# A change to a kernel

A Trainium2 kernel in raw Bass. Each change is traced through the code before it is run; then its result is given, and at the end why.

## The inputs

From the reference program:

~~~python
kernel_name = 'mk_adj_resnorm_d4_adj_r2_772e1b'
~~~

The reference program's inputs, by name, type and shape:

~~~text
x: float32 [2048, 256]
adj: int32 [2048, 2048]
L0_gnn_W_self: float32 [256, 256]
L0_gnn_b_self: float32 [256]
L0_gnn_W_nb: float32 [256, 256]
L0_gnn_b_nb: float32 [256]
L0_gnn_W_comb: float32 [512, 256]
L0_gnn_b_comb: float32 [256]
L1_gnn_in_W: float32 [256, 256]
L1_gnn_in_b: float32 [256]
L1_gnn_out_W: float32 [256, 256]
L1_gnn_out_b: float32 [256]
L1_gnn_r_W: float32 [256, 768]
L1_gnn_r_b: float32 [256]
L1_gnn_z_W: float32 [256, 768]
L1_gnn_z_b: float32 [256]
L1_gnn_h_W: float32 [256, 768]
L1_gnn_h_b: float32 [256]
L1_gnn_o1_W: float32 [256, 256]
L1_gnn_o1_b: float32 [256]
L1_gnn_o2_W: float32 [256, 256]
L1_gnn_o2_b: float32 [256]
L2_gnn_x2: float32 [2048, 256]
L2_gnn_v: float32 [2048, 256]
L3_gnn_W1: float32 [128, 256]
L3_gnn_w2: float32 [128]
L3_gnn_b2: float32 [1]
L3_gnn_w3: float32 [128]
L3_gnn_b3: float32 [1]
~~~

## The kernel

This version passes the check below. Parts that the changes do not touch are left out, as marked.

~~~python
from contextlib import ExitStack
import concourse.bass as bass
from concourse import mybir
P = 128
F32 = mybir.dt.float32
F32R = mybir.dt.float32r
BF16 = mybir.dt.bfloat16
F16 = mybir.dt.float16
I32 = mybir.dt.int32
F8 = mybir.dt.float8e4
ALU = mybir.AluOpType
ACT = mybir.ActivationFunctionType
AX = mybir.AxisListType
N = 2048
D = 256
T = N // P
FT = D // P
CH = 512
C = N // CH
TC = CH // P
STEPS = 5
HEADS = 8
HD = D // HEADS
EPS = 1e-5
NEG_INIT = -3.4e38
FINISH = 2
RING = 4
def program(nc, a, out):
    ctx = ExitStack()
    with ctx:
        def sem(name):
            return ctx.enter_context(nc.semaphore(name))
        def sb(name, shape, dt, scope=ctx):
            return scope.enter_context(nc.sbuf_tensor(name, shape, dt))
        x1_dram = nc.dram_tensor("x1_rows_scratch", [N, D], F32, kind="Internal").ap()
        ps = ctx.enter_context(nc.psum_tensor("ps", [P, 8, 512], F32))
        identf = sb("identf", [P, P], F32)
# ... lines 38 to 42 left out
        TURN = [6, 7, 1, 2, 3, 6, 7, 4]
# ... lines 44 to 50 left out
        first = ExitStack()
# ... lines 52 to 64 left out
        TT = sb("TT", [P, FT, CH], F32, fin)
# ... lines 66 to 68 left out
        SX = sb("SX", [P, 2, FT, CH], F32R, graph)
        RX = sb("RX", [P, 2, FT, CH], F32R, graph)
# ... lines 71 to 99 left out
        RT = sb("RT", [P, 2 * FT, gates], F32, prep)
        prep.close()
        U = sb("U", [P, 2, 2 * FT, CH], F32R, l1)
# ... lines 103 to 106 left out
        PT = sb("PT", [P, 2, 4, CH], F32, l2)
        before = ExitStack()
# ... lines 109 to 117 left out
        qst = sb("qst", [P, 2, HEADS, P], F32R, l2)
        qstk = sb("qstk", [P, HEADS, 4, HD], F32R, l2)
        oT2 = sb("oT2", [P, P], F32, l2)
# ... lines 121 to 230 left out
        s_qhi = sem("s_qhi")
        s_qlo = sem("s_qlo")
        s_qT = sem("s_qT")
        s_qout = [sem(f"s_qout{b}") for b in range(2)]
        s_score = sem("s_score")
        s_masked = sem("s_masked")
        s_neg = sem("s_neg")
        s_exp = sem("s_exp")
        s_T = sem("s_T")
        s_PT = {"act": sem("s_PT_act"), "dve": sem("s_PT_dve")}
        s_pv = sem("s_pv")
        s_o = sem("s_o")
        s_oT = sem("s_oT")
        s_att = sem("s_att")
        s_var2 = sem("s_var2")
        s_std2 = sem("s_std2")
# ... lines 247 to 257 left out
        s_l3 = sem("s_l3")
        s_neg3 = sem("s_neg3")
        s_exp3 = sem("s_exp3")
        s_T3 = sem("s_T3")
        s_T3_out = sem("s_T3_out")
        s_val = sem("s_val")
        s_val_out = sem("s_val_out")
        s_var3 = sem("s_var3")
        s_std3 = sem("s_std3")
        s_y3 = sem("s_y3")
        s_out = sem("s_out")
        s_dve = sem("s_dve")
        s_act = sem("s_act")
        x_rows = a["x"].rearrange("(t p) d -> p t d", p=P)
        adj_rows = a["adj"].rearrange("(t p) n -> t p n", p=P)
        x1_rows = x1_dram.rearrange("(t p) d -> p t d", p=P)
        W0_BITS = 6
        GROUPS = 2 * T
        TAKER = ["dve" if b % 4 == 3 else "act" for b in range(T)]
        TAKEN = {who: TAKER.count(who) for who in ("act", "dve")}
        def wait_block_taken(eng, g, b):
            who = TAKER[b]
            eng.wait_ge(s_PT[who], TAKEN[who] * g + TAKER[:b + 1].count(who))
        def take_block(eng, copy, g, b, has_before):
            eng.wait_ge(s_T, T * g + b + 1)
            q = b // 4
            if has_before or q >= 2:
                eng.wait_ge(s_pv, 4 * g + q - 1)
            copy(PT[:, q % 2, b % 4, :], ps[:, 4 + b % 2, :]).then_inc(s_PT[TAKER[b]], 1)
        def layer2(eng, slot):
            for gamma in range(4):
                for j in range(4):
                    slot(gamma // 2, gamma, gamma, j, gamma >= 1, gamma >= 2, True, True)
            with eng.Fori(1, T // 2 - 1) as i:
                for gamma in range(4):
                    for j in range(4):
                        slot(2 * i + gamma // 2, 4 * i + gamma, gamma, j, True, True, True, True)
            for gamma in range(4):
                for j in range(4):
                    slot(T - 2 + gamma // 2, GROUPS - 4 + gamma, gamma, j, True, True, True, gamma < 2)
            for j in range(4):
                slot(T, GROUPS, 0, j, True, True, False, False)
            for j in range(3):
                slot(T, GROUPS + 1, 1, j, False, True, False, False)
        block = ctx.enter_context(nc.Block())
        @block.gpsimd
        def _(pool):
            pool.memset(identf[:, :], 0.0).then_inc(s_const, 1)
            pool.memset(identh[:, :], 0.0).then_inc(s_const, 1)
            pool.memset(onesf[:, :], 1.0).then_inc(s_const, 1)
            pool.memset(onesh[:, :], 1.0).then_inc(s_const, 1)
            pool.memset(eps_col[:, :], EPS).then_inc(s_const, 1)
            pool.wait_ge(s_const, 5)
            for m in (identf, identh):
                pool.affine_select(out=m[:, :], in_=m[:, :], compare_op=ALU.not_equal, fill=1.0, base=0,
                                   pattern=[[-1, P]], channel_multiplier=1).then_inc(s_const, 1)
# ... lines 314 to 326 left out
            def bias_2(t, b, used):
                pool.wait_ge(s_adj2, 16 * t + 16)
                if used:
                    pool.wait_ge(s_neg, 8 * t - 8)
                pool.sem_inc(s_passed["pool"], 1)
                pool.tensor_scalar(bias2[:, b, :], adj2[:, :], 0.0, -9e15, ALU.is_le, ALU.mult).then_inc(s_bias2, 1)
            bias_2(0, 0, False)
            bias_2(1, 1, False)
            with pool.Fori(1, T // 2) as i:
                for b in range(2):
                    bias_2(2 * i + b, b, True)
            def bias_3(t, k, b, used):
                pool.wait_ge(s_adj3[b], 16 * k + 16)
                if used:
                    pool.wait_ge(s_neg3, t - 1)
                pool.sem_inc(s_passed["pool"], 1)
                pool.tensor_scalar(bias3[:, b, :], adj3[:, b, :], 0.0, -1e9, ALU.is_le, ALU.mult).then_inc(s_bias3, 1)
            bias_3(0, 0, 0, False)
            bias_3(1, 0, 1, False)
            with pool.Fori(1, T // 2) as i:
                for b in range(2):
                    bias_3(2 * i + b, i, b, True)
        @block.sync
        def _(sp):
# ... lines 351 to 353 left out
            sp.dma_start(w_raw[:, 4:8, :], a["L0_gnn_W_comb"].rearrange("(k p) d -> p k d", p=P)).then_inc(s_w0, 16)
            sp.dma_start(bcol0[:, 0:2], a["L0_gnn_b_self"].rearrange("(k p) -> p k", p=P), allow_slow_non_contiguous=True).then_inc(s_w0, 16)
            sp.dma_start(bcol0[:, 2:4], a["L0_gnn_b_nb"].rearrange("(k p) -> p k", p=P), allow_slow_non_contiguous=True).then_inc(s_w0, 16)
            sp.dma_start(bcomb[:, :], a["L0_gnn_b_comb"].rearrange("(a d) -> a d", a=1)).then_inc(s_w0, 16)
            for t in range(T):
# ... lines 359 to 371 left out
            for k, name in enumerate(("in", "out")):
                sp.dma_start(bcol1[:, 2 * k:2 * k + 2], a[f"L1_gnn_{name}_b"].rearrange("(k p) -> p k", p=P),
                             allow_slow_non_contiguous=True).then_inc(s_b1, 16)
            for k, name in enumerate(("r", "z", "h")):
                sp.dma_start(gb[:, 2 * k:2 * k + 2], a[f"L1_gnn_{name}_b"].rearrange("(k p) -> p k", p=P),
                             allow_slow_non_contiguous=True).then_inc(s_b1, 16)
            sp.wait_ge(s_state, 4 + C * STEPS)
            for k in range(2):
                sp.dma_start(oraw[:, 2 * k:2 * k + 2, :],
                             a[f"L1_gnn_o{k + 1}_W"].rearrange("(k p) d -> p k d", p=P)).then_inc(s_ow, 16)
            sp.dma_start(o1col[:, :], a["L1_gnn_o1_b"].rearrange("(k p) -> p k", p=P),
                         allow_slow_non_contiguous=True).then_inc(s_ow, 16)
            sp.dma_start(o2b[:, :], a["L1_gnn_o2_b"].rearrange("(a d) -> a d", a=1)).then_inc(s_ow, 16)
            def load_adj2(t, used):
                if used:
                    sp.wait_ge(s_bias2, t)
                sp.dma_start(adj2[:, :], adj_rows[t]).then_inc(s_adj2, 16)
# ... lines 389 to 414 left out
        def _(act):
            def copy(dst, src, **kw):
                return act.activation(dst, src, ACT.Copy, **kw)
            act.wait_ge(s_w0t, 1)
            copy(w_tr[:, 0:2, :], ps[:, 4, :]).then_inc(s_w0t_out, 1)
            act.wait_ge(s_w0t, 2)
            copy(w_tr[:, 2:4, :], ps[:, 5, :]).then_inc(s_w0t_out, 1)
            for k in range(2):
                act.wait_ge(s_w0c, k + 1)
                copy(W0[:, 2 * k:2 * k + 2, :], ps[:, k, :]).then_inc(s_w0c_out, 1)
            act.wait_ge(s_w0c, 3)
            copy(bias0[:, :], ps[:, 2, 0:D]).then_inc(s_w0c_out, 1)
            for n in range(2 * C):
                f, c = n // C, n % C
                act.wait_ge(s_xt, n + 1)
                copy(xT[:, f, c * CH:(c + 1) * CH], ps[:, 4 + n % 2, :]).then_inc(s_xt_out, 1)
            def tadj_out(t):
                for h in range(2):
                    act.wait_ge(s_tadj, 2 * t + h + 1)
                    copy(At8[:, 8 * h:8 * h + 8, t * P:(t + 1) * P],
                         ps[:, 6 + h, :].bitcast(F16).rearrange("p (b n) -> p b n", n=P),
                         saturate=False).then_inc(s_tadj_out, 1)
            def x1t_out(c):
                for f in range(FT):
                    act.wait_ge(s_x1t, FT * c + f + 1)
                    copy(xT[:, f, c * CH:(c + 1) * CH], ps[:, 4 + f, :]).then_inc(s_x1t_out, 1)
            for t in range(TC):
                tadj_out(t)
# ... lines 443 to 451 left out
            for c in range(C):
                copy(dsum[:, c * CH:(c + 1) * CH], ps[32 * c:32 * c + 8, 0, :]).then_inc(s_deg_out, 1)
            for n in range(9):
                g, kk = n // 3, n % 3
                act.wait_ge(s_gt, n + 1)
                dst = (RT[:, 2 * kk:2 * kk + 2, g * D:(g + 1) * D] if kk < 2 else Wg[:, 0, 4:6, g * D:(g + 1) * D])
                copy(dst, ps[:, 4 + n % 2, :].rearrange("p (k n) -> p k n", k=2)).then_inc(s_gt_out, 1)
            for n in range(4):
                act.wait_ge(s_wg, n + 1)
                copy(Wg[:, 0, n, :], ps[:, 2 * (n % 2):2 * (n % 2) + 2, :].rearrange("p a b -> p (a b)")[:, 0:gates])\
                    .then_inc(s_wg_out, 1)
            with act.Fori(0, STEPS) as i:
# ... lines 464 to 468 left out
                for c in range(C):
                    act.wait_ge(s_state, 4 * i + 4 + c)
                    copy(SX[:, 0, :, :], xT[:, :, c * CH:(c + 1) * CH]).then_inc(s_shi, 1)
                    for g in range(2 * FT):
                        act.wait_ge(s_prod, 16 * i + 4 * c + g + 1)
                        act.activation(U[:, 0, g, :], ps[:, g, :], ACT.Copy, scale=1.0 / 2048).then_inc(s_U, 1)
                    for j in range(2 * FT):
                        act.wait_ge(s_gate, 24 * i + 6 * c + j + 1)
                        act.activation(gz[:, j, :], ps[:, 4 + j, :], ACT.Sigmoid, bias=gb[:, j:j + 1])\
                            .then_inc(s_r if j < 2 else s_z, 1)
                        if j == 1:
                            act.wait_ge(s_rs, 8 * i + 2 * c + 1)
                            copy(RX[:, 0, :, :], gz[:, 0:2, :]).then_inc(s_rhi, 1)
                    act.wait_ge(s_gate, 24 * i + 6 * c + 6)
                    for f in range(FT):
                        act.activation(gz[:, f, :], ps[:, 4 + f, :], ACT.Tanh, bias=gb[:, 4 + f:5 + f]).then_inc(s_h, 1)
            for k in range(2):
                act.wait_ge(s_ot, k + 1)
                copy(oT[:, 2 * k:2 * k + 2, :], ps[:, k, :].rearrange("p (k n) -> p k n", k=2)).then_inc(s_ot_out, 1)
            act.wait_ge(s_ot, 3)
            copy(bias1[:, :], ps[:, 2, 0:D]).then_inc(s_ot_out, 1)
            for c in range(C):
                if c >= 1:
# ... lines 492 to 494 left out
                    act.activation(TT[:, g, :], ps[:, 4 + g, :], ACT.Tanh, bias=o1col[:, g:g + 1]).then_inc(s_o1_out, 1)
            act.wait_ge(s_var1, 1)
            act.activation(rstd[:, :], mv[:, :, 1], ACT.Sqrt, bias=eps_col[:, 0:1]).then_inc(s_std1, 1)
            for t in range(T):
                b = t % 2
                act.wait_ge(s_kin[b], 16 * (t // 2 + 1))
                if t >= 2:
                    act.wait_ge(s_kt, 2 * (t - 1))
                for r in (0, 2):
                    copy(kstk[:, b, :, r, :], kin[:, b, :].rearrange("p (h d) -> p h d", h=HEADS)).then_inc(s_khi, 1)
                act.wait_ge(s_kt, 2 * t + 1)
                copy(kst[:, 0:4, t * P:(t + 1) * P], ps[:, 4, :].rearrange("p (h n) -> p h n", h=4))\
                    .then_inc(s_kout[0], 1)
            SCALE = float(HD) ** -0.5
            def q_hi(t):
                for r in (0, 1):
                    act.activation(qstk[:, :, r, :], xr[:, t, :].rearrange("p (h d) -> p h d", h=HEADS), ACT.Copy,
                                   scale=SCALE).then_inc(s_qhi, 1)
            def q_out(t, b):
                act.wait_ge(s_qT, 2 * t + 1)
                copy(qst[:, b, 0:4, :], ps[:, 7, :].rearrange("p (h n) -> p h n", h=4)).then_inc(s_qout[0], 1)
            act.wait_ge(s_x2, T)
            q_hi(0)
            q_out(0, 0)
            def slot(t, g, gamma, j, has1, has2, front, more):
                hh, n = gamma % 2, 4 * g + j
                ring = 4 * gamma + j
                if has2 and j == 1:
                    act.wait_ge(s_pv, 4 * g - 4)
                    copy(oT2[:, :], ps[:, 6, 0:P]).then_inc(s_o, 1)
                if more and hh == 1 and j == 0:
                    q_hi(t + 1)
                if more and hh == 1 and j == 3:
                    q_out(t + 1, (gamma // 2 + 1) % 2)
                if has1:
                    for b in range(4 * j, 4 * j + 4):
                        if TAKER[b] == "act":
                            take_block(act, copy, g - 1, b, has2)
                if front:
                    act.wait_ge(s_neg, n + 1)
                    act.activation(prob[:, 4 * hh + j, :], prob[:, 4 * hh + j, :], ACT.Exp, bias=neg2[:, ring:ring + 1],
                                   accum_out=rsum2[:, ring:ring + 1]).then_inc(s_exp, 1)
            layer2(act, slot)
            act.wait_ge(s_var2, 1)
            act.activation(rstd[:, :], mv[:, :, 1], ACT.Sqrt, bias=eps_col[:, 0:1]).then_inc(s_std2, 1)
            act.wait_ge(s_u, 1)
            copy(u23[:, :, :], ps[:, 0, 0:4].rearrange("p (f k) -> p f k", f=FT)).then_inc(s_u_out, 1)
            copy(bc23[:, :], ps[:, 0, 4:6]).then_inc(s_u_out, 1)
            act.wait_ge(s_u_out, 2)
            for n in range(FT * C):
                f, c = n % FT, n // FT
                act.wait_ge(s_x3t, n + 1)
                copy(x3T[:, f, c * CH:(c + 1) * CH], ps[:, 4 + n % 2, :]).then_inc(s_x3t_out, 1)
            for c in range(C):
                act.wait_ge(s_f, c + 2)
                act.activation(f2[:, c * CH:(c + 1) * CH], ps[:, 2 + c % 2, :], ACT.Identity, bias=bc23[:, 1:2])\
                    .then_inc(s_f_out, 1)
            def tile3(t, b, first):
                act.wait_ge(s_neg3, t + 1)
                act.activation(coef[:, b, :], coef[:, b, :], ACT.Exp, bias=neg3[:, b:b + 1],
                               accum_out=rsum3[:, b:b + 1]).then_inc(s_exp3, 1)
                for c in range(C):
                    act.wait_ge(s_T3, C * t + c + 1)
                    copy(coefT[:, b, c * CH:(c + 1) * CH], ps[:, 2 + c, :]).then_inc(s_T3_out, 1)
            with act.Fori(0, T // 2) as i:
                for b in range(2):
                    tile3(2 * i + b, b, False)
            act.wait_ge(s_var3, 1)
            act.activation(rstd[:, :], mv[:, :, 1], ACT.Sqrt, bias=eps_col[:, 0:1]).then_inc(s_std3, 1)
        @block.tensor
        def _(pe):
            pe.wait_ge(s_const, 7)
            pe.wait_ge(s_w0, 16 * W0_BITS)
            for k in range(2):
                for i in range(2):
                    for j in range(2):
                        mm = pe.transpose(ps[:, 4 + k, j * D + i * P:j * D + (i + 1) * P],
                                          w_raw[:, 2 * k + i, j * P:(j + 1) * P], identf[:, :])
                mm.then_inc(s_w0t, 1)
            for k in range(2):
# ... lines 575 to 581 left out
            for j in range(4):
                pe.matmul(ps[:, 2, 0:D], bstat[:, j, :], w_raw[:, 4 + j, :], start=(j == 0), stop=False)
            pe.matmul(ps[:, 2, 0:D], onesf[0:1, :], bcomb[:, :], start=False, stop=True).then_inc(s_w0c, 1)
            pe.wait_ge(s_x, 16)
            for n in range(2 * C):
                f, c = n // C, n % C
                if n < 2:
                    pe.wait_ge(s_w0t_out, n + 1)
                else:
                    pe.wait_ge(s_xt_out, n - 1)
                for q in range(TC):
                    mm = pe.transpose(ps[:, 4 + n % 2, q * P:(q + 1) * P],
                                      x32[:, c * TC + q, f * P:(f + 1) * P], identf[:, :])
                mm.then_inc(s_xt, 1)
            def transpose_adj(t):
                pe.wait_ge(s_cast, t + 1)
                for h in range(2):
                    if t >= 1:
                        pe.wait_ge(s_tadj_out, 2 * t - 1 + h)
                    bank = ps[:, 6 + h, :].bitcast(F16)
                    for b in range(8):
                        m = 8 * h + b
                        mm = pe.transpose(bank[:, b * P:(b + 1) * P], a16[:, t % TC, m * P:(m + 1) * P], identh[:, :])
                    mm.then_inc(s_tadj, 1)
            def aggregate(c):
# ... lines 607 to 636 left out
            def transpose_x1(c):
                pe.wait_ge(s_x1, TC * (c + 1))
                for f in range(FT):
                    if c >= 1:
                        pe.wait_ge(s_x1t_out, FT * (c - 1) + f + 1)
                    for q in range(TC):
                        mm = pe.transpose(ps[:, 4 + f, q * P:(q + 1) * P], y0[:, q, f * P:(f + 1) * P], identf[:, :])
                    mm.then_inc(s_x1t, 1)
# ... lines 645 to 700 left out
            def turn(i, p):
                pe.wait_ge(s_state, 4 * i + p // 2 + 1)
                if p in (5, 6):
                    pe.wait_ge(s_rows, 8 * i + p - 4)
                for t in range(2):
                    for f in range(FT):
                        n = 2 * p + t
                        mm = pe.transpose(ps[:, TURN[p], t * D + f * P:t * D + (f + 1) * P],
                                          xT[:, f, n * P:(n + 1) * P], identf[:, :])
                mm.then_inc(s_turn, 1)
            with pe.Fori(0, STEPS) as i:
# ... lines 712 to 714 left out
                for c in range(C):
                    moving = [At8, At8, A8, A8]
                    for g in range(2 * FT):
# ... lines 718 to 724 left out
                        for m in range(T):
# ... lines 726 to 730 left out
                            for s in range(2):
                                mm = pe.matmul(ps[:, g, :], rows16[:, m, s, f * P:(f + 1) * P],
                                               moving[g][:, m, c * CH:(c + 1) * CH], start=(m == 0 and s == 0),
                                               stop=(m == T - 1 and s == 1))
                        mm.then_inc(s_prod, 1)
                    cols = slice(c * CH, (c + 1) * CH)
                    def gate(j):
                        o, w = ps[:, 4 + j % 4, :], slice(j * P, (j + 1) * P)
                        pe.matmul(o, dw[:, w], drows[:, cols], start=True, stop=False)
                        def three(k, src, f, last=False):
                            for wp, xp in ((0, 0), (0, 1), (1, 0)):
                                mm = pe.matmul(o, Wg[:, wp, k, w], src[:, xp, f, :], start=False,
                                               stop=(last and wp == 1))
                            return mm
                        if j == 0:
                            pe.wait_ge(s_slo, 4 * i + c + 1)
# ... lines 747 to 749 left out
                        for g in range(2 * FT):
                            if j == 0:
                                pe.wait_ge(s_Ulo, 16 * i + 4 * c + g + 1)
                            mm = three(g, U, g, j < 4 and g == 3)
                        if j >= 4:
                            pe.wait_ge(s_rs, 8 * i + 2 * c + 2)
# ... lines 756 to 768 left out
            for k in range(2):
                for j in range(2):
                    for i in range(2):
                        mm = pe.transpose(ps[:, k, j * D + i * P:j * D + (i + 1) * P],
                                          oraw[:, 2 * k + i, j * P:(j + 1) * P], identf[:, :])
                mm.then_inc(s_ot, 1)
            pe.matmul(ps[:, 2, 0:D], onesf[0:1, :], o2b[:, :], start=True, stop=True).then_inc(s_ot, 1)
            pe.wait_ge(s_ot_out, 2)
            for c in range(C):
# ... lines 778 to 785 left out
                for q in range(TC):
                    n = c * TC + q
                    if n >= 2:
                        pe.wait_ge(s_y1, n - 1)
                    for k in range(FT):
                        mm = pe.matmul(ps[:, 6 + q % 2, 0:D], TT[:, k, q * P:(q + 1) * P], oT[:, 2 + k, :],
                                       start=(k == 0), stop=(k == 1))
                    mm.then_inc(s_o2, 1)
            for t in range(T):
                pe.wait_ge(s_klo, 2 * t + 2)
                for hh in range(2):
                    if t >= 1:
                        pe.wait_ge(s_kout[hh], t)
                    for h in range(4):
                        mm = pe.transpose(ps[:, 4 + hh, h * P:(h + 1) * P],
                                          kstk[:, t % 2, 4 * hh + h, :, :].bitcast(F32).rearrange("p a b -> p (a b)"),
                                          identf[:, :])
                    mm.then_inc(s_kt, 1)
            def turn_q(t, hh):
                if hh == 0:
                    pe.wait_ge(s_qlo, 2 * t + 2)
                else:
                    pe.wait_ge(s_qout[0], t + 1)
                for h in range(4):
                    mm = pe.transpose(ps[:, 7, h * P:(h + 1) * P],
                                      qstk[:, 4 * hh + h, :, :].bitcast(F32).rearrange("p a b -> p (a b)"),
                                      identf[:, :])
                mm.then_inc(s_qT, 1)
            turn_q(0, 0)
            turn_q(0, 1)
            for hh in range(2):
                pe.wait_ge(s_kout[hh], T)
            pe.wait_ge(s_v, 16)
            def products(g, q):
                hh = q[1]
                for who in ("act", "dve"):
                    wait_block_taken(pe, g, max(b for b in range(4 * q[0] + 4) if TAKER[b] == who))
                for b in range(4 * q[0], 4 * q[0] + 4):
                    for h in range(4):
                        col = (4 * hh + h) * HD
                        mm = pe.matmul(ps[h * HD:(h + 1) * HD, 6, 0:P], v_sb[:, b, col:col + HD],
                                       PT[:, q[0] % 2, b % 4, h * P:(h + 1) * P], start=(b == 0), stop=(b == T - 1),
                                       tile_position=(0, h * HD))
                mm.then_inc(s_pv, 1)
            def scores(t, g, gamma, j, u, first):
                h = 4 * (gamma % 2) + j
                if j == 0 and u == 0:
                    pe.wait_ge(s_qout[gamma % 2], t + 1)
                if not first:
                    pe.wait_ge(s_masked, 2 * (4 * g + j) + u - 1)
                for w in range(2):
                    mm = pe.matmul(ps[:, 2 * u + w, :], qst[:, gamma // 2, h, :],
                                   kst[:, h, (2 * u + w) * CH:(2 * u + w + 1) * CH], start=True, stop=True)
                mm.then_inc(s_score, 1)
            def slot(t, g, gamma, j, has1, has2, front, more):
                hh = gamma % 2
                if j < 3:
                    ahead = (t, g, gamma, j + 1)
                else:
                    ahead = (t + hh, g + 1, (gamma + 1) % 4, 0)
                is_ahead = front and (more or gamma < 3 or j < 3)
                if has1 and j == 0:
                    pe.wait_ge(s_exp, 4 * g)
                for b in range(4 * j, 4 * j + 4):
                    if b % 4 == 2 and is_ahead:
                        scores(*ahead, 0, False)
                    if has1:
                        if b >= 2:
                            wait_block_taken(pe, g - 1, b - 2)
                        elif has2:
                            wait_block_taken(pe, g - 2, b + 14)
                        for h in range(4):
                            mm = pe.transpose(ps[:, 4 + b % 2, h * P:(h + 1) * P],
                                              prob[:, 4 * (1 - hh) + h, b * P:(b + 1) * P], identf[:, :])
                        mm.then_inc(s_T, 1)
                if has2 and j == 1:
                    pe.wait_ge(s_o, g - 1)
                    pe.transpose(ps[:, 7, 0:P], oT2[:, :], identf[:, :]).then_inc(s_oT, 1)
                if j == 0:
                    if has2:
                        products(g - 2, (3, hh))
                elif has1:
                    products(g - 1, (j - 1, 1 - hh))
                if is_ahead:
                    scores(*ahead, 1, False)
                if more and hh == 1 and j >= 2:
                    if j == 2:
                        if has2:
                            pe.wait_ge(s_att, g - 1)
                    turn_q(t + 1, j - 2)
            for u in range(2):
                scores(0, 0, 0, 0, u, True)
            layer2(pe, slot)
            pe.wait_ge(s_w3, 16 * 5)
            for f in range(FT):
                pe.matmul(ps[:, 0, 2 * f:2 * f + 2], W1[:, f * P:(f + 1) * P], w23[:, :], start=True, stop=True)
            pe.matmul(ps[:, 0, 4:6], onesf[0:1, :], b23[:, :], start=True, stop=True).then_inc(s_u, 1)
            for n in range(FT * C):
                f, c = n % FT, n // FT
                pe.wait_ge(s_x3, TC * (c + 1))
                if n >= 2:
                    pe.wait_ge(s_x3t_out, n - 1)
                for q in range(TC):
                    mm = pe.transpose(ps[:, 4 + n % 2, q * P:(q + 1) * P], xr[:, c * TC + q, f * P:(f + 1) * P],
                                      identf[:, :])
                mm.then_inc(s_x3t, 1)
            pe.wait_ge(s_x3t_out, FT * C)
            pe.wait_ge(s_u_out, 3)
# ... lines 894 to 905 left out
            pe.wait_ge(s_f_out, C)
            def tile3(t, b, first, used):
                pe.wait_ge(s_exp3, t + 1)
                if used:
                    pe.wait_ge(s_val_out, t - 1)
                for c in range(C + 1):
                    if c < C:
                        if not first:
                            pe.wait_ge(s_T3_out, C * t + c - 3)
                        for q in range(TC):
                            m = c * TC + q
                            mm = pe.transpose(ps[:, 2 + c, q * P:(q + 1) * P], coef[:, b, m * P:(m + 1) * P],
                                              identf[:, :])
                        mm.then_inc(s_T3, 1)
                    if c >= 1:
# ... lines 921 to 924 left out
                mm.then_inc(s_val, 1)
            tile3(0, 0, True, False)
            tile3(1, 1, False, False)
            with pe.Fori(1, T // 2) as i:
                for b in range(2):
                    tile3(2 * i + b, b, False, True)
        @block.vector
        def _(dve):
            steps = [0]
            def link(ins):
                steps[0] += 1
                ins.then_inc(s_dve, 1)
                dve.wait_ge(s_dve, steps[0])
# ... lines 938 to 949 left out
            def cast(t):
                dve.wait_ge(s_adj[t % 2], 16 * (t // 2 + 1))
                if t >= TC:
                    dve.wait_ge(s_tadj, 2 * (t - TC + 1))
                    dve.wait_ge(s_cast8, t - TC + 1)
                dve.tensor_copy(a16[:, t % TC, :], stage[:, t % 2, :]).then_inc(s_cast, 1)
                dve.wait_ge(s_cast, t + 1)
                dve.tensor_copy(A8[:, t, :], a16[:, t % TC, :], saturate=False).then_inc(s_cast8, 1)
            def mask(c, m):
                n = c * T + m
                if m == 0:
                    dve.wait_ge(s_tadj_out, 2 * TC * (c + 1))
                if n >= RING:
                    dve.wait_ge(s_agg_m, n - RING + 1)
                dve.tensor_scalar(mk[:, m % RING, :], At8[:, m, c * CH:(c + 1) * CH], 0.0, None, ALU.is_gt).then_inc(s_mask, 1)
            def mean_of_neighbours(c):
                dve.wait_ge(s_agg_m, T * (c + 1))
                if c >= 1:
                    dve.wait_ge(s_lin, TC * c)
                link(dve.tensor_scalar(rdeg[:, :], ps[:, 2, :], 1.0, None, ALU.max))
                link(dve.reciprocal(rdeg[:, :], rdeg[:, :]))
                for f in range(FT):
                    last = dve.tensor_tensor(aggT[:, f, :], ps[:, f, :], rdeg[:, :], ALU.mult)
                last.then_inc(s_agg_out, 1)
# ... lines 974 to 995 left out
            def normalise(c):
                dve.wait_ge(s_std0, c + 1)
                r = rstd[:, c * TC:(c + 1) * TC]
                link(dve.reciprocal(r, r))
                for q in range(TC):
                    n = c * TC + q
                    dve.tensor_scalar(y0[:, q, :], y0[:, q, :], mv[:, n, 0:1], rstd[:, n:n + 1], ALU.subtract,
                                      ALU.mult).then_inc(s_x1, 1)
# ... lines 1004 to 1037 left out
            def split_rows(dst, src, masks):
                link(dve.tensor_copy(dst, src))
                link(dve.tensor_tensor(src, src, dst.bitcast(F32), ALU.subtract))
                link(dve.tensor_scalar(src, src, dmask[:, masks + 1:masks + 2], None, ALU.mult))
                return dve.scalar_tensor_tensor(dst, dst.bitcast(F32), dmask[:, masks:masks + 1], src, ALU.mult, ALU.add)
# ... lines 1043 to 1091 left out
            for c in range(C):
                dve.wait_ge(s_x1r[c % 2], 16 * (c // 2 + 1))
                for q in range(TC):
# ... lines 1095 to 1101 left out
                    if n == T - 1:
                        ins.then_inc(s_var1, 1)
                    else:
                        link(ins)
            dve.wait_ge(s_std1, 1)
            link(dve.reciprocal(rstd[:, :], rstd[:, :]))
            for n in range(T):
                dve.tensor_scalar(xr[:, n, :], xr[:, n, :], mv[:, n, 0:1], rstd[:, n:n + 1], ALU.subtract,
                                  ALU.mult).then_inc(s_x2, 1)
            for t in range(T):
                b = t % 2
                for r in (0, 1):
                    dve.wait_ge(s_khi, 2 * t + r + 1)
                    dve.tensor_tensor(kstk[:, b, :, 2 * r + 1, :], kin[:, b, :].rearrange("p (h d) -> p h d", h=HEADS),
                                      kstk[:, b, :, 2 * r, :].bitcast(F32), ALU.subtract).then_inc(s_klo, 1)
                dve.wait_ge(s_kt, 2 * t + 2)
                dve.tensor_copy(kst[:, 4:8, t * P:(t + 1) * P], ps[:, 5, :].rearrange("p (h n) -> p h n", h=4))\
                    .then_inc(s_kout[1], 1)
            SCALE = float(HD) ** -0.5
            def q_lo(t):
                for r in (0, 1):
                    dve.wait_ge(s_qhi, 2 * t + r + 1)
                    dve.scalar_tensor_tensor(qstk[:, :, 2 + r, :], xr[:, t, :].rearrange("p (h d) -> p h d", h=HEADS),
                                             SCALE, qstk[:, :, r, :].bitcast(F32), ALU.mult, ALU.subtract)\
                        .then_inc(s_qlo, 1)
            def q_out(t, b):
                dve.wait_ge(s_qT, 2 * t + 2)
                dve.tensor_copy(qst[:, b, 4:8, :], ps[:, 7, :].rearrange("p (h n) -> p h n", h=4)).then_inc(s_qout[1], 1)
            q_lo(0)
            q_out(0, 0)
            def slot(t, g, gamma, j, has1, has2, front, more):
                hh, n = gamma % 2, 4 * g + j
                ring = 4 * gamma + j
                if has2 and j == 2:
                    old = (gamma + 2) % 4
                    rows = xr[:, t - 1, hh * P:(hh + 1) * P]
                    base = FINISH * (g - 2)
                    dve.wait_ge(s_exp, 4 * g - 4)
                    dve.reciprocal(rinv2[:, :], rsum2[:, 4 * old:4 * old + 4]).then_inc(s_fin2, 1)
                    dve.wait_ge(s_oT, g - 1)
                    dve.wait_ge(s_fin2, base + 1)
                    dve.tensor_tensor(row2[:, hh * P:(hh + 1) * P].rearrange("p (h d) -> p h d", h=4),
                                      ps[:, 7, 0:P].rearrange("p (h d) -> p h d", h=4),
                                      rinv2[:, :].unsqueeze(2).broadcast_to([P, 4, HD]), ALU.mult).then_inc(s_att, 1)
                    dve.wait_ge(s_att, g - 1)
                    dve.tensor_tensor(row2[:, hh * P:(hh + 1) * P], rows, row2[:, hh * P:(hh + 1) * P], ALU.add).then_inc(s_fin2, 1)
                    if hh == 1:
                        dve.wait_ge(s_fin2, base + 2)
                        dve.sem_inc(s_passed["dve"], 1)
                        dve.bn_stats(stats[:, 0, :], row2[:, :]).then_inc(s_stat2, 1)
                        dve.tensor_copy(xr[:, t - 1, :], row2[:, :]).then_inc(s_stat2, 1)
                        dve.wait_ge(s_stat2, 4 * t - 2)
                        dve.sem_inc(s_passed["dve"], 1)
                        dve.bn_aggr(mv1[:, :], stats[:, 0, :]).then_inc(s_stat2, 1)
                        dve.wait_ge(s_stat2, 4 * t - 1)
                        dve.tensor_copy(mv[:, t - 1, :], mv1[:, :]).then_inc(s_stat2, 1)
                if front:
                    if hh == 0 and j == 0:
                        dve.wait_ge(s_bias2, t + 1)
                    if has2:
                        dve.wait_ge(s_T, T * (g - 1))
                    for u in range(2):
                        half = slice(u * 1024, (u + 1) * 1024)
                        dve.wait_ge(s_score, 2 * n + u + 1)
                        dve.sem_inc(s_passed["dve"], 1)
                        dve.tensor_tensor_reduce(prob[:, 4 * hh + j, half],
                                                 ps[:, 2 * u:2 * u + 2, :].rearrange("p a b -> p (a b)"),
                                                 bias2[:, gamma // 2, half], 1.0, NEG_INIT, ALU.add, ALU.max,
                                                 mx2[:, ring, u:u + 1]).then_inc(s_masked, 1)
                    dve.wait_ge(s_masked, 2 * n + 2)
                    dve.tensor_scalar(neg2[:, ring:ring + 1], mx2[:, ring, 0:1], mx2[:, ring, 1:2], -1.0, ALU.max,
                                      ALU.mult).then_inc(s_neg, 1)
                if more and hh == 1 and j == 1:
                    q_lo(t + 1)
                if has1:
                    for b in range(4 * j, 4 * j + 4):
                        if TAKER[b] == "dve":
                            take_block(dve, dve.tensor_copy, g - 1, b, has2)
                if more and hh == 1 and j == 3:
                    q_out(t + 1, (gamma // 2 + 1) % 2)
            layer2(dve, slot)
            dve.wait_ge(s_stat2, 4 * T)
            dve.sem_inc(s_var2, 1)
            dve.wait_ge(s_std2, 1)
            link(dve.reciprocal(rstd[:, :], rstd[:, :]))
            for n in range(T):
                dve.tensor_scalar(xr[:, n, :], xr[:, n, :], mv[:, n, 0:1], rstd[:, n:n + 1], ALU.subtract,
                                  ALU.mult).then_inc(s_x3, 1)
            dve.wait_ge(s_u_out, 2)
            for f in range(FT):
                last = dve.tensor_scalar(u3b[:, f, :], onesf[:, :], u23[:, f, 1:2], None, ALU.mult)
            last.then_inc(s_u_out, 1)
            dve.wait_ge(s_f, 1)
            link(dve.tensor_scalar(f1[:, :], ps[:, 1, 0:T], bc23[:, 0:1], None, ALU.add))
            dve.wait_ge(s_f_out, C)
            def logits3(t, b, k, used):
                w = coef[:, b, :]
                dve.wait_ge(s_adj3[b], 16 * k + 16)
                if used:
                    dve.wait_ge(s_T3, C * (t - 1))
                dve.scalar_tensor_tensor(w, f2[:, :], f1[:, t:t + 1] if isinstance(t, int) else f1[:, bass.ds(t, 1)],
                                         adj3[:, b, :], ALU.add, ALU.mult).then_inc(s_logit, 1)
                dve.wait_ge(s_logit, t + 1)
# ... lines 1205 to 1212 left out
            def finish3(t, b):
# ... lines 1214 to 1230 left out
                dve.tensor_copy(mv[:, t, :], mv3[:, :]).then_inc(s_f3, 1)
            logits3(0, 0, 0, False)
            logits3(1, 1, 0, False)
            finish3(0, 0)
            with dve.Fori(1, T // 2) as i:
                for b in range(2):
                    logits3(2 * i + b, b, i, True)
                    finish3(2 * i + b - 1, 1 - b)
            finish3(T - 1, 1)
# ... lines 1240 to 1246 left out
NAMES = ["x", "adj", "L0_gnn_W_self", "L0_gnn_b_self", "L0_gnn_W_nb", "L0_gnn_b_nb", "L0_gnn_W_comb", "L0_gnn_b_comb",
# ... lines 1248 to 1250 left out
def kernel(**inputs):
# ... lines 1252 to 1254 left out
    from concourse.bass_utils import run_bass_kernel_spmd as _run
    nc = _bacc.Bacc("TRN2", target_bir_lowering=False, num_devices=1)
    arrays, args = {}, {}
    for name in NAMES:
        v = _np.ascontiguousarray(inputs[name])
        arrays[f"in_{name}_dram"] = v
        args[name] = nc.dram_tensor(f"in_{name}_dram", v.shape, _mybir.dt.from_np(v.dtype), kind="ExternalInput").ap()
    out = nc.dram_tensor("out_0_dram", (N, D), F32, kind="ExternalOutput").ap()
# ... lines 1263 to 1266 left out
~~~

## The check

Each version is built for the chip and then run in the instruction-level simulator with its race detector on. The run must end, and the outputs must be finite and agree with the reference within bounds. A version can fail by a data race, a semaphore race, a deadlock, NaN or inf, wrong values, a read of memory that it has not written, or a refusal by the build. The simulator fills memory that was never written with NaN and refuses most reads of bytes that still belong to an earlier tile.

## Change 1, to the kernel above

~~~diff
--- before.py
+++ after.py
@@ -278,12 +278,38 @@
         def wait_block_taken(eng, g, b):
             who = TAKER[b]
             eng.wait_ge(s_PT[who], TAKEN[who] * g + TAKER[:b + 1].count(who))
-        def take_block(eng, copy, g, b, has_before):
+        RING_BANKS = (4, 5, 7)
+        USERS = []
+        for hh in range(2):
+            for j in range(4):
+                USERS += [("p", hh, b) for b in range(4 * j, 4 * j + 4)]
+                USERS += [("o", hh, 0)] if j == 1 else []
+                USERS += [("q", hh, j - 2)] if hh == 1 and j >= 2 else []
+        assert len(USERS) % len(RING_BANKS) == 0
+        def bank_of(kind, hh, n):
+            return RING_BANKS[USERS.index((kind, hh, n)) % len(RING_BANKS)]
+        def wait_bank_free(eng, t, kind, hh, n):
+            at = USERS.index((kind, hh, n))
+            while True:
+                at -= len(RING_BANKS)
+                tile = t if at >= 0 else t - 1
+                kind, hh, n = USERS[at % len(USERS)]
+                if isinstance(tile, int) and tile < 0:
+                    return
+                first = isinstance(tile, int) and 2 * tile + hh
+                if kind == "p" and (first is False or first >= 1):
+                    return wait_block_taken(eng, 2 * tile + hh - 1, n)
+                if kind == "o" and (first is False or first >= 2):
+                    return eng.wait_ge(s_att, 2 * tile + hh - 1)
+                if kind == "q" and not (isinstance(tile, int) and tile >= T - 1):
+                    return eng.wait_ge(s_qout[n], tile + 2)
+                assert isinstance(tile, int)
+        def take_block(eng, copy, hh, g, b, has_before):
             eng.wait_ge(s_T, T * g + b + 1)
             q = b // 4
             if has_before or q >= 2:
                 eng.wait_ge(s_pv, 4 * g + q - 1)
-            copy(PT[:, q % 2, b % 4, :], ps[:, 4 + b % 2, :]).then_inc(s_PT[TAKER[b]], 1)
+            copy(PT[:, q % 2, b % 4, :], ps[:, bank_of("p", hh, b), :]).then_inc(s_PT[TAKER[b]], 1)
         def layer2(eng, slot):
             for gamma in range(4):
                 for j in range(4):
@@ -510,12 +536,12 @@
                 for r in (0, 1):
                     act.activation(qstk[:, :, r, :], xr[:, t, :].rearrange("p (h d) -> p h d", h=HEADS), ACT.Copy,
                                    scale=SCALE).then_inc(s_qhi, 1)
-            def q_out(t, b):
+            def q_out(t, b, bank):
                 act.wait_ge(s_qT, 2 * t + 1)
-                copy(qst[:, b, 0:4, :], ps[:, 7, :].rearrange("p (h n) -> p h n", h=4)).then_inc(s_qout[0], 1)
+                copy(qst[:, b, 0:4, :], ps[:, bank, :].rearrange("p (h n) -> p h n", h=4)).then_inc(s_qout[0], 1)
             act.wait_ge(s_x2, T)
             q_hi(0)
-            q_out(0, 0)
+            q_out(0, 0, 7)
             def slot(t, g, gamma, j, has1, has2, front, more):
                 hh, n = gamma % 2, 4 * g + j
                 ring = 4 * gamma + j
@@ -525,11 +551,11 @@
                 if more and hh == 1 and j == 0:
                     q_hi(t + 1)
                 if more and hh == 1 and j == 3:
-                    q_out(t + 1, (gamma // 2 + 1) % 2)
+                    q_out(t + 1, (gamma // 2 + 1) % 2, bank_of("q", 1, 0))
                 if has1:
                     for b in range(4 * j, 4 * j + 4):
                         if TAKER[b] == "act":
-                            take_block(act, copy, g - 1, b, has2)
+                            take_block(act, copy, hh, g - 1, b, has2)
                 if front:
                     act.wait_ge(s_neg, n + 1)
                     act.activation(prob[:, 4 * hh + j, :], prob[:, 4 * hh + j, :], ACT.Exp, bias=neg2[:, ring:ring + 1],
@@ -801,18 +827,16 @@
                                           kstk[:, t % 2, 4 * hh + h, :, :].bitcast(F32).rearrange("p a b -> p (a b)"),
                                           identf[:, :])
                     mm.then_inc(s_kt, 1)
-            def turn_q(t, hh):
-                if hh == 0:
-                    pe.wait_ge(s_qlo, 2 * t + 2)
-                else:
-                    pe.wait_ge(s_qout[0], t + 1)
+            def turn_q(t, hh, bank):
+                pe.wait_ge(s_qlo, 2 * t + 2)
                 for h in range(4):
-                    mm = pe.transpose(ps[:, 7, h * P:(h + 1) * P],
+                    mm = pe.transpose(ps[:, bank, h * P:(h + 1) * P],
                                       qstk[:, 4 * hh + h, :, :].bitcast(F32).rearrange("p a b -> p (a b)"),
                                       identf[:, :])
                 mm.then_inc(s_qT, 1)
-            turn_q(0, 0)
-            turn_q(0, 1)
+            turn_q(0, 0, 7)
+            pe.wait_ge(s_qout[0], 1)
+            turn_q(0, 1, 7)
             for hh in range(2):
                 pe.wait_ge(s_kout[hh], T)
             pe.wait_ge(s_v, 16)
@@ -850,17 +874,15 @@
                     if b % 4 == 2 and is_ahead:
                         scores(*ahead, 0, False)
                     if has1:
-                        if b >= 2:
-                            wait_block_taken(pe, g - 1, b - 2)
-                        elif has2:
-                            wait_block_taken(pe, g - 2, b + 14)
+                        wait_bank_free(pe, t, "p", hh, b)
                         for h in range(4):
-                            mm = pe.transpose(ps[:, 4 + b % 2, h * P:(h + 1) * P],
+                            mm = pe.transpose(ps[:, bank_of("p", hh, b), h * P:(h + 1) * P],
                                               prob[:, 4 * (1 - hh) + h, b * P:(b + 1) * P], identf[:, :])
                         mm.then_inc(s_T, 1)
                 if has2 and j == 1:
                     pe.wait_ge(s_o, g - 1)
-                    pe.transpose(ps[:, 7, 0:P], oT2[:, :], identf[:, :]).then_inc(s_oT, 1)
+                    wait_bank_free(pe, t, "o", hh, 0)
+                    pe.transpose(ps[:, bank_of("o", hh, 0), 0:P], oT2[:, :], identf[:, :]).then_inc(s_oT, 1)
                 if j == 0:
                     if has2:
                         products(g - 2, (3, hh))
@@ -869,10 +891,8 @@
                 if is_ahead:
                     scores(*ahead, 1, False)
                 if more and hh == 1 and j >= 2:
-                    if j == 2:
-                        if has2:
-                            pe.wait_ge(s_att, g - 1)
-                    turn_q(t + 1, j - 2)
+                    wait_bank_free(pe, t, "q", 1, j - 2)
+                    turn_q(t + 1, j - 2, bank_of("q", 1, j - 2))
             for u in range(2):
                 scores(0, 0, 0, 0, u, True)
             layer2(pe, slot)
@@ -1124,11 +1144,11 @@
                     dve.scalar_tensor_tensor(qstk[:, :, 2 + r, :], xr[:, t, :].rearrange("p (h d) -> p h d", h=HEADS),
                                              SCALE, qstk[:, :, r, :].bitcast(F32), ALU.mult, ALU.subtract)\
                         .then_inc(s_qlo, 1)
-            def q_out(t, b):
+            def q_out(t, b, bank):
                 dve.wait_ge(s_qT, 2 * t + 2)
-                dve.tensor_copy(qst[:, b, 4:8, :], ps[:, 7, :].rearrange("p (h n) -> p h n", h=4)).then_inc(s_qout[1], 1)
+                dve.tensor_copy(qst[:, b, 4:8, :], ps[:, bank, :].rearrange("p (h n) -> p h n", h=4)).then_inc(s_qout[1], 1)
             q_lo(0)
-            q_out(0, 0)
+            q_out(0, 0, 7)
             def slot(t, g, gamma, j, has1, has2, front, more):
                 hh, n = gamma % 2, 4 * g + j
                 ring = 4 * gamma + j
@@ -1141,7 +1161,7 @@
                     dve.wait_ge(s_oT, g - 1)
                     dve.wait_ge(s_fin2, base + 1)
                     dve.tensor_tensor(row2[:, hh * P:(hh + 1) * P].rearrange("p (h d) -> p h d", h=4),
-                                      ps[:, 7, 0:P].rearrange("p (h d) -> p h d", h=4),
+                                      ps[:, bank_of("o", hh, 0), 0:P].rearrange("p (h d) -> p h d", h=4),
                                       rinv2[:, :].unsqueeze(2).broadcast_to([P, 4, HD]), ALU.mult).then_inc(s_att, 1)
                     dve.wait_ge(s_att, g - 1)
                     dve.tensor_tensor(row2[:, hh * P:(hh + 1) * P], rows, row2[:, hh * P:(hh + 1) * P], ALU.add).then_inc(s_fin2, 1)
@@ -1176,9 +1196,9 @@
                 if has1:
                     for b in range(4 * j, 4 * j + 4):
                         if TAKER[b] == "dve":
-                            take_block(dve, dve.tensor_copy, g - 1, b, has2)
+                            take_block(dve, dve.tensor_copy, hh, g - 1, b, has2)
                 if more and hh == 1 and j == 3:
-                    q_out(t + 1, (gamma // 2 + 1) % 2)
+                    q_out(t + 1, (gamma // 2 + 1) % 2, bank_of("q", 1, 1))
             layer2(dve, slot)
             dve.wait_ge(s_stat2, 4 * T)
             dve.sem_inc(s_var2, 1)
~~~

### Trace

1. The diff in order.
- Setup: adds `RING_BANKS = (4, 5, 7)`, `USERS`, `bank_of` and `wait_bank_free`. `take_block` gains `hh` and reads `bank_of("p", hh, b)`.
- ACT: `q_out` takes a bank, 7 for tile 0 and `bank_of("q", 1, 0)` later. `take_block` is passed `hh`.
- PE: `turn_q` takes a bank and its `s_qout[0]` wait moves out, kept only for tile 0.
- PE slot: block transposes use the ring with `wait_bank_free`, replacing `wait_block_taken` at distance 2. The oT2 transpose gets a ring bank and a new wait. The q turns swap the `s_att` wait for `wait_bank_free`.
- DVE: `q_out`, the attention read and `take_block` use the ring banks.

2. `USERS` by index. hh=0: p0..p7 at 0..7, o at 8, p8..p15 at 9..16. hh=1: p0..p7 at 17..24, o at 25, p8..p11 at 26..29, q0 at 30, p12..p15 at 31..34, q1 at 35. The length is 36, divisible by 3, so the assert holds and each user keeps its bank across tiles. PE issues in slot j: four blocks, then o at j=1, then q at the end of j=2 and j=3. That is the list's order.

3. Do readers and writer agree on banks? hh=0 p0 is index 0, bank 4; hh=1 p0 is index 17, bank 7. Writer: `ps[:, bank_of("p", hh, b), ...]`. Reader: `take_block(act, copy, hh, g - 1, b, has2)` with the same slot hh. The o reader uses `bank_of("o", hh, 0)`: bank 7 for hh=0, bank 5 for hh=1, as the writer does. q0 is bank 4 and q1 is bank 7 on both sides. Products stay in bank 6 and scores in 0..3. These agree.

4. First trips. In g=1 (t=0, hh=1), p0 has index 17. The walk visits 14, 11, 8, 5, 2: blocks give `first = 0`, and o at 8 also gives 0, so each falls to the assert with an int tile. Index -1 gives tile -1 and returns. Is bank 7 free of q tile 0? PE already passed `pe.wait_ge(s_qout[gamma % 2], t + 1)` for gamma 0 and for gamma 1 (the look-ahead in slot g=0, j=3), so both copies are done. Banks 4 and 5 are covered by `pe.wait_ge(s_kout[hh], T)`. `0 is False` is false in Python, so tile 0 is not mistaken for a register. p3 of g=1, index 20, finds index 17 with first=1 and waits for block 0 of group 0: act count 1. Right.

5. Middle trip, t=5, with register tiles. p2 of hh=0 has index 2, at=-1, which is q1 of tile 4: wait `s_qout[1] >= 6`. Tile 4's slot turned q for tile 5, and copies for tiles 0..5 make 6. Right. p10 of hh=0, index 11, finds o at 8: wait `s_att >= 9`; slot g=10 raises s_att to g-1=9. Right. p14 of hh=1, index 33, finds q0 at 30: `s_qout[0] >= 7`. ACT performs `q_out` at the start of j=3, before its block takes, and PE issued q0 at the end of j=2, so nothing circles. The attention read is at the head of DVE's j=2 work, needing the o transpose from PE's j=1, so the p10 wait also resolves.

6. Is the removed wait in `turn_q(t, 1)` needed? It protected shared bank 7. q0 and q1 now have banks 4 and 7, and q1 (index 35) waits for p13 at index 32. Data readiness still comes from `pe.wait_ge(s_qlo, 2 * t + 2)`. The removed `s_att` wait protected o in bank 7; p10 of hh=0 and p10 of hh=1 (index 28, after o at 25) now wait on it. These removals close.

7. PT and prob reuse: `take_block` keeps `eng.wait_ge(s_pv, 4 * g + q - 1)` and DVE keeps `dve.wait_ge(s_T, T * (g - 1))`. A deeper ring does not alter either count.

8. The drain. T=16, GROUPS=32. `slot(T, GROUPS, 0, j, True, True, False, False)` transposes blocks of group 31. p0: at=-3, index 33, p14 of tile 15, hh=1, giving group 2*15+1-1=30, a real group. p2: at=-1 is q1 of tile 15, skipped because tile >= T-1; the next, at=-4, is p13 of tile 15, group 30. o: index 8 finds p5 of tile 16, hh=0, group 31. All are taken.

9. The last group of slots is `slot(T, GROUPS + 1, 1, j, False, True, False, False)` for j in range(3). With has1 False no blocks are transposed or taken, but `if has2 and j == 1` holds, so PE runs `wait_bank_free(pe, 16, "o", 1, 0)`. Does the walk skip the absent blocks? Index 25 minus 3 is 22, which is ("p", 1, 5), with at >= 0 so tile=16. `first = 2*16 + 1 = 33`, and `first >= 1` is true. It returns `wait_block_taken(eng, 32, 5)`. There is an upper guard for "q" but none for "p".

10. The number waited for: `TAKER[5]` is "act" (5 % 4 = 1), TAKEN["act"] is 12, and `TAKER[:6]` holds five "act" entries (0, 1, 2, 4, 5). The wait is s_PT["act"] >= 12*32 + 5 = 389.

11. The number reachable: ACT calls `take_block` only under `if has1`, for g=1..32, so groups 0..31, 12 each: 384. `take_block` is the only printed incrementer of `s_PT`. In slot g=33 ACT takes nothing. The semaphore stops at 384 and PE never passes.

12. What follows from it: PE never issues the oT2 transpose for g=33, so `s_oT` stays at 31 while DVE waits for `s_oT >= 32` in j=2, and the stats, `s_var2` and layer 3 wait behind it. ACT has no `take_block` left to run, so nothing releases it.

13. Does anything fail earlier? Counts in steps 4 to 8 match on the first, middle and drain trips; new operands are PSUM banks of the same tensor, read by ACT and DVE and written by PE, in fp32. No unordered reuse of a bank was found. The build sees only integers and register expressions, and `assert isinstance(tile, int)` is not reached with a register tile, since first False or a non-int tile returns in every branch.

14. Forecast: the ring works until the drain, where PE waits for 389 on a semaphore that ends at 384. This is certain on every schedule, so the run should hang.

Verdict before the run: it deadlocks (chance of passing: 2 in 100).

### Result

The version deadlocked.

~~~text
DeadlockException: Deadlock detected!
simulate(): machine quiescent with 38 timeline(s) still parked — deadlock:
  core 0 I-130: parked on SemWait { wait: SyncWait { sync_type: semaphore, id: 213, ant_name: Some("s_adj30"), wait_mode: sem_ge_imm, wait_value: Some(16), wait_reg: None }, receive_overhead_ns: 8 }
  core 0 I-1606: parked on SemWait { wait: SyncWait { sync_type: semaphore, id: 203, ant_name: Some("s_var2"), wait_mode: sem_ge_imm, wait_value: Some(1), wait_reg: None }, receive_overhead_ns: 8 }
  core 0 I-279: parked on SemWait { wait: SyncWait { sync_type: semaphore, id: 203, ant_name: Some("s_var2"), wait_mode: sem_ge_imm, wait_value: Some(1), wait_reg: None }, receive_overhead_ns: 0 }
  core 0 I-6933: parked on SemWait { wait: SyncWait { sync_type: semaphore, id: 197, ant_name: Some("s_PT_act"), wait_mode: sem_ge_imm, wait_value: Some(389), wait_reg: None }, receive_overhead_ns: 29 }
[cut]
~~~

## Trying a fix

Steps 9 to 11 found it: the cut message parks I-6933 on `s_PT_act` at 389, the wait for block 5 of group 32, while only 384 increments exist. `wait_bank_free` needs an upper bound on "p" users, so that absent blocks are skipped and the walk continues.

~~~diff
--- before.py
+++ after.py
@@ -298,5 +298,5 @@
                     return
                 first = isinstance(tile, int) and 2 * tile + hh
-                if kind == "p" and (first is False or first >= 1):
+                if kind == "p" and (first is False or 1 <= first <= GROUPS):
                     return wait_block_taken(eng, 2 * tile + hh - 1, n)
                 if kind == "o" and (first is False or first >= 2):
~~~

For g=33 the walk skips indices 22 and 19 and stops at 16, block 15 of group 31 in bank 5. It waits for `s_PT["dve"]` at 4*31 + 4 = 128, the final count, which `products(31, (3, 1))` already awaited in the slot before. Group 32's slots have first = 32 and keep their waits. Register tiles are untouched. The remaining risk is a race that the hang hid or one resting on left-out lines. Chance of passing: 93 in 100.

The patched version passed the check.

The run confirms the cause: the hang is gone, and the three-bank ring passes whole (the patched version was not run on a chip). The patch cures the fault; its remaining wait at the last oT2 transpose, on block 15 of group 31, adds no order, since `products(31, (3, 1))` had it, and nothing of the change is given up. "Group 32's slots have first = 32" is too broad: for blocks 0 to 2 the walk steps into tile 15, where `first` is 31.

## Why change 1 failed

The rule comes from the code: a `wait_ge` passes only if the increments that are issued reach its value. Before the change, PE's waits before the block transposes stood under `if has1`, and the oT2 transpose in bank 7 waited only for `s_o`. In the closing slots only `products(31, (3, 1))` still waited for blocks, those of group 31, which are all taken, so no absent block was asked for. A chip would hang too: the Trainium skill's page on debugging hangs lists unsatisfiable semaphore waits as a cause.

The trace in hindsight. The forecast was right. Steps 9 to 11 decided it, and the message bears them out. Step 12's chain through `s_oT` to `s_var2` agrees with the two timelines parked on `s_var2`. The pass of the patched version, which keeps the three-bank ring and every wait but the faulty one, bears out in the simulator the bank reuse of steps 4 to 8.

To carry over. When waits are derived by walking a cyclic list of buffer users, evaluate the walk in the drain slots too, where some users no longer run, and compare each resulting value with the semaphore's final count.
